# SBUF placement of the split operands: T1, gs0, the gbuf_x overlay and wc moved by spacer tensors in `layer`

A Trainium2 kernel in raw Bass, reviewed for correctness before it was run.

## The reference

~~~python
import numpy as np
import jax
import jax.numpy as jnp
def _softmax(x, axis=-1):
    return jax.nn.softmax(x, axis=axis)
def _gelu(x):
    return jax.nn.gelu(x, approximate=True)
def _silu(x):
    return jax.nn.silu(x)
def _sigmoid(x):
    return jax.nn.sigmoid(x)
def _layernorm(x, axis=-1, eps=1e-05):
    m = jnp.mean(x, axis=axis, keepdims=True)
    v = jnp.var(x, axis=axis, keepdims=True)
    return (x - m) / jnp.sqrt(v + eps)
def _scatter_add(tgt, idx, src, axis=0):
    return tgt.at[idx].add(src)
def _segment_sum(src, seg, n):
    return jax.ops.segment_sum(src, seg, n)
kernel_name = 'mk_cond_seq_d1_seqx_r2_598c37'
def setup_inputs(seed: int=0):
    np.random.seed(seed)
    _w = jnp.asarray
    def _rec_inputs():
        import jax
        import jax.numpy as jnp
        _rk = jax.random.key(seed)
        x = -0.0005207 + 1.001 * jax.random.normal(jax.random.fold_in(_rk, 1), (64, 128, 512), jnp.float32)
        _lenS = 128 - jax.random.randint(jax.random.fold_in(_rk, 7), (64,), 0, max(1, 128 // 4) + 1, jnp.int32)
        _lenS2 = 128 - jax.random.randint(jax.random.fold_in(_rk, 8), (64,), 0, max(1, 128 // 4) + 1, jnp.int32)
        itok_B_34_63 = jax.random.randint(jax.random.fold_in(_rk, 12), (64,), 34, 64, jnp.int32)
        fside_Bx16xSxS_0 = -1.47943e-05 + 1.00017 * jax.random.normal(jax.random.fold_in(_rk, 13), (64, 16, 128, 128), jnp.float32)
        _validS = jnp.arange(128)[None, :] < _lenS[:, None]
        _validS2 = jnp.arange(128)[None, :] < _lenS2[:, None]
        _causal = jnp.tril(jnp.ones((128, 128), dtype=bool))
        mask_Bx1xSxS_bk0 = jnp.logical_not(jnp.broadcast_to(_validS[:, None, None, :], (64, 1, 128, 128)))
        return (x, itok_B_34_63, fside_Bx16xSxS_0, mask_Bx1xSxS_bk0)
    x, itok_B_34_63, fside_Bx16xSxS_0, mask_Bx1xSxS_bk0 = _rec_inputs()
    def _L0_cond_setup():
        import jax, jax.numpy as jnp
        import numpy as np
        import math
        D_MODEL = 512
        N_HEAD = 16
        HEAD_DIM = D_MODEL // N_HEAD
        D_FF = 2048
        NUM_STEPS = 100.0
        RESCALE = 4000.0
        EPS = 1e-05
        def _sin_emb(t):
            half = D_MODEL // 2
            x = t.astype(jnp.float32) / NUM_STEPS * RESCALE
            freqs = jnp.exp(jnp.arange(half, dtype=jnp.float32) * (-math.log(10000.0) / (half - 1)))
            e = x[:, None] * freqs[None, :]
            return jnp.concatenate([jnp.sin(e), jnp.cos(e)], axis=-1)
        def _ln(x):
            m = jnp.mean(x, axis=-1, keepdims=True)
            v = jnp.var(x, axis=-1, keepdims=True)
            return (x - m) / jnp.sqrt(v + EPS)
        def _gelu2(x):
            return x * jax.nn.sigmoid(1.702 * x)
        key = jax.random.key(seed)
        ks = jax.random.split(key, 24)
        B, S, D, F = (4, 256, D_MODEL, D_FF)
        std = 0.02
        inp = {'src': jax.random.normal(ks[0], (B, S, D), dtype=jnp.float32), 'src_mask': jax.random.randint(ks[1], (B, 1, S, S), 0, 2).astype(bool), 'timestep': jax.random.randint(ks[2], (B,), 0, 100, dtype=jnp.int32), 'attention_bias': jax.random.normal(ks[3], (B, N_HEAD, S, S), dtype=jnp.float32), 'W_ada': jax.random.normal(ks[4], (D, 2 * D), dtype=jnp.float32) * std, 'b_ada': jnp.zeros((2 * D,), dtype=jnp.float32), 'Wq': jax.random.normal(ks[5], (D, D), dtype=jnp.float32) * std, 'bq': jnp.zeros((D,), dtype=jnp.float32), 'Wk': jax.random.normal(ks[6], (D, D), dtype=jnp.float32) * std, 'bk': jnp.zeros((D,), dtype=jnp.float32), 'Wv': jax.random.normal(ks[7], (D, D), dtype=jnp.float32) * std, 'bv': jnp.zeros((D,), dtype=jnp.float32), 'Wo': jax.random.normal(ks[8], (D, D), dtype=jnp.float32) * std, 'bo': jnp.zeros((D,), dtype=jnp.float32), 'W1': jax.random.normal(ks[9], (D, F), dtype=jnp.float32) * std, 'b1': jnp.zeros((F,), dtype=jnp.float32), 'W2': jax.random.normal(ks[10], (F, D), dtype=jnp.float32) * std, 'b2': jnp.zeros((D,), dtype=jnp.float32), 'g2': jnp.ones((D,), dtype=jnp.float32), 'beta2': jnp.zeros((D,), dtype=jnp.float32)}
        return inp
    _L0_cond_all = _L0_cond_setup()
    _L0_cond_in = {k: v for k, v in _L0_cond_all.items() if k in ('W_ada', 'b_ada', 'Wq', 'bq', 'Wk', 'bk', 'Wv', 'bv', 'Wo', 'bo', 'W1', 'b1', 'W2', 'b2', 'g2', 'beta2')}
    del _L0_cond_all
    return {'x': x, 'itok_B_34_63': itok_B_34_63, 'fside_Bx16xSxS_0': fside_Bx16xSxS_0, 'mask_Bx1xSxS_bk0': mask_Bx1xSxS_bk0, 'L0_cond_W_ada': _L0_cond_in['W_ada'], 'L0_cond_b_ada': _L0_cond_in['b_ada'], 'L0_cond_Wq': _L0_cond_in['Wq'], 'L0_cond_bq': _L0_cond_in['bq'], 'L0_cond_Wk': _L0_cond_in['Wk'], 'L0_cond_bk': _L0_cond_in['bk'], 'L0_cond_Wv': _L0_cond_in['Wv'], 'L0_cond_bv': _L0_cond_in['bv'], 'L0_cond_Wo': _L0_cond_in['Wo'], 'L0_cond_bo': _L0_cond_in['bo'], 'L0_cond_W1': _L0_cond_in['W1'], 'L0_cond_b1': _L0_cond_in['b1'], 'L0_cond_W2': _L0_cond_in['W2'], 'L0_cond_b2': _L0_cond_in['b2'], 'L0_cond_g2': _L0_cond_in['g2'], 'L0_cond_beta2': _L0_cond_in['beta2']}
def reference(x, itok_B_34_63, fside_Bx16xSxS_0, mask_Bx1xSxS_bk0, L0_cond_W_ada, L0_cond_b_ada, L0_cond_Wq, L0_cond_bq, L0_cond_Wk, L0_cond_bk, L0_cond_Wv, L0_cond_bv, L0_cond_Wo, L0_cond_bo, L0_cond_W1, L0_cond_b1, L0_cond_W2, L0_cond_b2, L0_cond_g2, L0_cond_beta2):
    import jax
    import jax.numpy as jnp
    def _L0_cond_ref(src, src_mask, timestep, attention_bias, W_ada, b_ada, Wq, bq, Wk, bk, Wv, bv, Wo, bo, W1, b1, W2, b2, g2, beta2):
        import jax, jax.numpy as jnp
        import numpy as np
        import math
        D_MODEL = 512
        N_HEAD = 16
        HEAD_DIM = D_MODEL // N_HEAD
        D_FF = 2048
        NUM_STEPS = 100.0
        RESCALE = 4000.0
        EPS = 1e-05
        def _sin_emb(t):
            half = D_MODEL // 2
            x = t.astype(jnp.float32) / NUM_STEPS * RESCALE
            freqs = jnp.exp(jnp.arange(half, dtype=jnp.float32) * (-math.log(10000.0) / (half - 1)))
            e = x[:, None] * freqs[None, :]
            return jnp.concatenate([jnp.sin(e), jnp.cos(e)], axis=-1)
        def _ln(x):
            m = jnp.mean(x, axis=-1, keepdims=True)
            v = jnp.var(x, axis=-1, keepdims=True)
            return (x - m) / jnp.sqrt(v + EPS)
        def _gelu2(x):
            return x * jax.nn.sigmoid(1.702 * x)
        B, S, D = src.shape
        emb = jax.nn.silu(_sin_emb(timestep)) @ W_ada + b_ada
        scale, shift = jnp.split(emb[:, None, :], 2, axis=-1)
        x = _ln(src) * (1.0 + scale) + shift
        q = (x @ Wq + bq).reshape(B, S, N_HEAD, HEAD_DIM).transpose(0, 2, 1, 3)
        k = (x @ Wk + bk).reshape(B, S, N_HEAD, HEAD_DIM).transpose(0, 2, 1, 3)
        v = (x @ Wv + bv).reshape(B, S, N_HEAD, HEAD_DIM).transpose(0, 2, 1, 3)
        scores = jnp.einsum('bhqd,bhkd->bhqk', q / math.sqrt(HEAD_DIM), k)
        scores = scores + attention_bias
        scores = jnp.where(src_mask, -jnp.inf, scores.astype(jnp.float32))
        probs = jax.nn.softmax(scores, axis=-1).astype(v.dtype)
        ctx = jnp.einsum('bhqk,bhkd->bhqd', probs, v)
        ctx = ctx.transpose(0, 2, 1, 3).reshape(B, S, D)
        x = x + (ctx @ Wo + bo)
        h = _ln(x) * g2 + beta2
        ff = _gelu2(h @ W1 + b1) @ W2 + b2
        return x + ff
    x = _L0_cond_ref(x, mask_Bx1xSxS_bk0, itok_B_34_63, fside_Bx16xSxS_0, L0_cond_W_ada, L0_cond_b_ada, L0_cond_Wq, L0_cond_bq, L0_cond_Wk, L0_cond_bk, L0_cond_Wv, L0_cond_bv, L0_cond_Wo, L0_cond_bo, L0_cond_W1, L0_cond_b1, L0_cond_W2, L0_cond_b2, L0_cond_g2, L0_cond_beta2)
    return x
_drawn_inputs = setup_inputs
def setup_inputs(seed=0):
    import zlib
    import numpy as np
    out = dict(_drawn_inputs(seed))
    spreads = {'L0_cond_b_ada': (0.0, 0.1),
     'L0_cond_bq': (0.0, 0.8),
     'L0_cond_bk': (0.0, 0.8),
     'L0_cond_bv': (0.0, 0.1),
     'L0_cond_bo': (0.0, 0.1),
     'L0_cond_b1': (0.0, 0.1),
     'L0_cond_b2': (0.0, 0.1),
     'L0_cond_g2': (1.0, 0.2),
     'L0_cond_beta2': (0.0, 0.36)}
    factors = {'L0_cond_Wq': 8.0, 'L0_cond_Wk': 8.0}
    for name, (base, spread) in spreads.items():
        noise = np.random.default_rng([zlib.crc32(name.encode()), seed]).standard_normal(out[name].shape)
        drawn = base * np.exp(spread * noise) if base else spread * noise
        out[name] = jnp.asarray(drawn.astype(out[name].dtype))
    for name, factor in factors.items():
        out[name] = (out[name] * factor).astype(out[name].dtype)
    return out
~~~

## The kernel before

This version passed the check below.

Parts that the change does not touch are left out, as marked.

~~~python
import math
from collections import namedtuple
from contextlib import ExitStack
import numpy as np
import concourse.bass as bass
from concourse import mybir
F32 = mybir.dt.float32
F32R = mybir.dt.float32r
I32 = mybir.dt.int32
U8 = mybir.dt.uint8
ACT = mybir.ActivationFunctionType
ALU = mybir.AluOpType
P = 128
EPS = 1e-5
NUM_STEPS, RESCALE = 100.0, 4000.0
LOWEST = -3.0e38
ROUND = 1.5 * 2.0**23
TWO_PI = 2.0 * math.pi
PI_A = 6.28125
PI_B = float(np.float32(np.round((TWO_PI - PI_A) * 2**20) / 2**20))
PI_C = TWO_PI - PI_A - PI_B
DMA = 16
# ... lines 23 to 44 left out
class FirstNorm:
    def __init__(self, nc, ctx, hold, x, ident, psX):
        sb = lambda name, shape, dt=F32: ctx.enter_context(nc.sbuf_tensor(name, shape, dt))
        sem = lambda name: hold.enter_context(nc.semaphore(name))
        B, _, DM = x.shape
# ... lines 50 to 108 left out
A_TYPE = ((4, 0, ALU.add, 3), (5, 4, ALU.subtract, 1), (6, 1, ALU.subtract, 0), (7, 2, ALU.subtract, 5))
B_TYPE = ((4, 0, ALU.subtract, 1), (5, 3, ALU.subtract, 4), (6, 3, ALU.subtract, 0), (7, 2, ALU.subtract, 5))
FACTOR = {1: (0, 0), 2: (1, 1), 3: (6, 2), 4: (2, 6), 5: (3, 3), 6: (4, 4), 7: (5, 5)}
RAW, COMBINED = slice(0, 3), slice(3, 7)
# ... lines 113 to 126 left out
class SecondNorm:
    def __init__(self, nc, ctx, hold, resid, ident, psX, NB, FF, r0, r, hTf, T):
        sb = lambda name, shape, dt=F32: ctx.enter_context(nc.sbuf_tensor(name, shape, dt))
        sem = lambda name: hold.enter_context(nc.semaphore(name))
        DM = resid.shape[2]
# ... lines 132 to 202 left out
class Weights:
    AT = (3, 4, 5, 6, 7, 1, 0, 2)
    def __init__(self, nc, hold, d, raw, wc, units):
        sem = lambda name: hold.enter_context(nc.semaphore(name))
        self.units, self.wc, self.raw = units, wc, raw
        self.rows1 = d["W1"].rearrange("(b c p) (a j f) -> p b a j c f", b=2, p=P, a=2, j=units)
        self.rows2 = d["W2"].rearrange("(a j p) (b n) -> a j p b n", a=2, p=P, b=2)
# ... lines 210 to 235 left out
    def high(self, act, m, piece):
        at_least(act, self.raw_in[self.place(m)], self.arrived(m))
        if piece:
            at_least(act, self.w_sums, m + 1)
        act.activation(self.wc[:, self.AT[m % self.units], 0, (RAW, COMBINED)[piece], :], self.of(m, piece), ACT.Copy).then_inc(self.w_hi, 1)
    def low(self, dve, m, piece):
        at_least(dve, self.w_hi, 2 * m + piece + 1)
        ops, at = (RAW, COMBINED)[piece], self.AT[m % self.units]
        dve.tensor_tensor(self.wc[:, at, 1, ops, :], self.of(m, piece), self.wc[:, at, 0, ops, :].bitcast(F32),
                          ALU.subtract).then_inc(self.w_ready, 1)
def setup_part(nc, block, hold, d, w, norm, ada_rows, bq_s, bk_c, bv_bc, raw_o, wo_in):
    B, DM = d["x"].shape[0], d["x"].shape[2]
    HALF, CH, HD = DM // 2, DM // P, DM // 16
    assert 2 * B == P
    ident = norm.ident
    with ExitStack() as ctx:
        sb = lambda name, shape, dt=F32: ctx.enter_context(nc.sbuf_tensor(name, shape, dt))
        sem = lambda name: hold.enter_context(nc.semaphore(name))
# ... lines 254 to 256 left out
        psB = [ctx.enter_context(nc.psum_tensor(f"psB{i}", [P, DM], F32)) for i in range(2)]
# ... lines 258 to 271 left out
        psT = ctx.enter_context(nc.psum_tensor("psT", [P, CH // 2, 2 * B], F32))
        psA = ctx.enter_context(nc.psum_tensor("psA", [B, 2, DM], F32))
# ... lines 274 to 443 left out
def attention_part(nc, block, hold, d, w, norm, ada_rows, resid, psD, bq_s, bk_c, bv_bc, raw_o, wo_in, second, weights):
    B, S, DM = d["x"].shape
    H = d["bias"].shape[1]
    HD, CH = DM // H, DM // P
    HG = P // HD
    G = H // HG
    PAIRS, UNROLL = B // 2, 4
    wq, wk, wv, wo = w
    with ExitStack() as ctx:
        sb = lambda name, shape, dt=F32: ctx.enter_context(nc.sbuf_tensor(name, shape, dt))
        sem = lambda name: hold.enter_context(nc.semaphore(name))
# ... lines 455 to 464 left out
        psS = [ctx.enter_context(nc.psum_tensor(f"psS{i}", [P, HG, S], F32)) for i in range(G)]
        psC = ctx.enter_context(nc.psum_tensor("psC", [P, G, P], F32))
# ... lines 467 to 915 left out
def feed_part(nc, block, hold, d, norm, weights, places, resid, gated, psX, out):
    B, S, DM = d["x"].shape
    NB, J, wc, T, b1_c, ident = norm.NB, weights.units, weights.wc, norm.T, norm.b1_c, norm.ident
    GROUPS = B // NB
    LAST, K, H = GROUPS - 1, GROUPS * J, 2 * P
    with ExitStack() as ctx:
        sem = lambda name: hold.enter_context(nc.semaphore(name))
        gu, s1p, (p1c, p5c), rd, gs, gbuf, gbuf_x, (c1, e2, e4, u2d, u3d, e5), b2_bc = places
        two = lambda t: t.rearrange("p (i n) -> p i n", i=2)
        bb = b2_bc
        bank = lambda name: ctx.enter_context(nc.psum_tensor(name, [P, 512], F32))
# ... lines 927 to 944 left out
        UP_ORDER = (1, 6, 7, 5, 2, 4, 3)
        ACC_ORDER = (1, 2, 4, 6, 7, 5, 3)
        DRAIN_ORDER, COPY_ORDER = (1, 6, 7, 5, 3), (2, 4)
# ... lines 948 to 986 left out
        def columns(k, s):
            return gbuf_x if fixed(k) and k == 1 else gbuf[s]
        def has(n, ahead):
            return not fixed(n) or n + ahead < GROUPS
        @block.sync
        def _(sp):
            def store_g(k, s):
                at_least(sp, g_sums, k + 1)
                sp.dma_start(gated_units[:, bass.ds(k, 1), 0:4 * H], gu[:, s, :, :].rearrange("p q n -> p (q n)").unsqueeze(1)).then_inc(g_out[s], DMA)
                sp.dma_start(gated_units[:, bass.ds(k, 1), 4 * H:], s1p[:, s % 2, :].unsqueeze(1)).then_inc(g_out[s], DMA)
            def load_g(k, s):
                t = columns(k, s)
# ... lines 999 to 1068 left out
        def _(pool):
            def c22_u4(k, s):
                at_least(pool, u3_ready, k + 1)
                at_least(pool, p5_copied, k + 1)
                pool.tensor_tensor(gu[:, s, 3, :], gu[:, s, 2, :], p5c[:, :], ALU.add).then_inc(c22_ready, 1)
                pool.tensor_tensor(gu[:, s, 0, :], gu[:, s, 0, :], p5c[:, :], ALU.add).then_inc(u4_ready, 1)
            def gather(k, s):
                at_least(pool, g1_done, k + 1)
                at_least(pool, g2_done, k + 1)
                at_least(pool, g_out[(s - 2) % 4], ((k - s) // 4 + (1 if s >= 2 else 0)) * 2 * DMA)
                pool.tensor_tensor(s1p[:, s % 2, :], gu[:, s, 0, :], gu[:, s, 3, :], ALU.add).then_inc(g_first, 1)
                at_least(pool, g_first, k + 1)
                pool.tensor_tensor(gu[:, s, 0, :], gu[:, s, 1, :], gu[:, s, 0, :], ALU.subtract).then_inc(g_sums, 1)
            def up(n, j, u, first):
                k = n * J + j
# ... lines 1084 to 1117 left out
            def finish(n, u, m):
                r11, r12, r21, r22 = quarters(u)
                to, by = ((r11, c1), (r11, e2), (u2d, e5), (r12, u2d), (r21, u3d), (r21, e4), (e5, u3d), (r22, e5))[m]
                at_least(pool, drained, n * 5 + 5)
                at_least(pool, copied, n * 2 + 2)
# ... lines 1123 to 1138 left out
            r11, r12, r21, r22 = quarters(LAST % 2)
            for m, (to, by) in enumerate(((r11, c1), (r11, e2), (r21, u3d), (r21, e4))):
                at_least(pool, drained, LAST * 5 + 3)
                at_least(pool, copied, LAST * 2 + 2)
# ... lines 1143 to 1145 left out
        def _(act):
# ... lines 1147 to 1154 left out
            def gate_first(k, j, s):
                at_least(act, c11_ready, k + 1)
                at_least(act, c12_ready, k + 1)
                act.activation(gu[:, s, 0:2, :], gu[:, s, 0:2, :], ACT.Gelu_apprx_sigmoid, bias=b1_c[:, j:j + 1]).then_inc(g1_done, 1)
            def gate_second(k, j, s):
                at_least(act, c21_ready, k + 1)
                act.activation(gu[:, s, 2:4, :], gu[:, s, 2:4, :], ACT.Gelu_apprx_sigmoid,
                               bias=b1_c[:, J + j:J + j + 1]).then_inc(g2_done, 1)
            def up(n, j, u, first):
# ... lines 1164 to 1207 left out
            def drain(n):
                for m, i in enumerate(COPY_ORDER):
                    at_least(act, acc_done, (n * J + (J - 1)) * 7 + (ACC_ORDER.index(i) + 1))
                    at_least(act, y_part, (n - 1) * 8 + (2, 6)[m])
                    act.activation((e2, e4)[m], two(acc[i]), ACT.Copy).then_inc(copied, 1)
            def down(n, j, u, first):
                k = n * J + j
# ... lines 1215 to 1223 left out
                weights.high(act, 1, piece)
            run(act, up, down, before_down)
        @block.vector
        def _(dve):
            def u2_u3(k, s):
                at_least(dve, g_out[s], (k - s) // 4 * 2 * DMA)
                at_least(dve, up_done, after(k, 6))
                at_least(dve, p1_copied, k + 1)
                dve.tensor_tensor(gu[:, s, 0, :], psU[6][:, 0:H], p1c[:, :], ALU.add).then_inc(u2_ready, 1)
                at_least(dve, up_done, after(k, 7))
                at_least(dve, u2_ready, k + 1)
                dve.tensor_tensor(gu[:, s, 2, :], psU[7][:, 0:H], gu[:, s, 0, :], ALU.add).then_inc(u3_ready, 1)
            def c11(k, s):
                at_least(dve, up_done, after(k, 2))
                dve.tensor_tensor(gu[:, s, 1, :], psU[2][:, 0:H], p1c[:, :], ALU.add).then_inc(c11_ready, 1)
            def c21(k, s):
                at_least(dve, up_done, after(k, 4))
                at_least(dve, c22_ready, k + 1)
                dve.tensor_tensor(gu[:, s, 2, :], psU[4][:, 0:H], gu[:, s, 2, :], ALU.add).then_inc(c21_ready, 1)
            def c12(k, s):
                at_least(dve, up_done, after(k, 3))
                at_least(dve, u4_ready, k + 1)
                dve.tensor_tensor(gu[:, s, 0, :], psU[3][:, 0:H], gu[:, s, 0, :], ALU.add).then_inc(c12_ready, 1)
            def early(n, j, u, first):
                if first:
                    if j == 2:
                        for b in range(2):
                            dve.wait_ge(norm.stored[b], B // 2 * DMA)
                    if j == 6:
                        norm.low(dve, n + 1, 1 - u, 0, 0)
                    if j == 7:
                        norm.low(dve, n + 1, 1 - u, 1, 0)
                elif has(n, 1):
                    if j == 0:
                        norm.normalize(dve, n + 1, 2)
                        norm.normalize(dve, n + 1, 3)
                    if j in (3, 4):
                        norm.low(dve, n + 1, 1 - u, 0, j - 3)
                    if j in (6, 7):
                        norm.low(dve, n + 1, 1 - u, 1, j - 6)
                if not first and has(n, 2) and j == 5:
                    norm.statistics(dve, n + 2, 0)
                    norm.statistics(dve, n + 2, 1)
                if fixed(n) and n == LAST:
                    if j == 7:
                        low(0, 0, 0)
            def late(n, j, u, first):
                if first:
                    if j == 6:
                        norm.low(dve, n + 1, 1 - u, 0, 1)
                if has(n, 2):
                    if first and j in (6, 7):
                        norm.statistics(dve, n + 2, 2 * (j - 6))
                        norm.statistics(dve, n + 2, 2 * (j - 6) + 1)
                    if not first and j in (5, 6):
                        norm.statistics(dve, n + 2, j - 3)
                    if j == (7 if first else 6):
                        norm.spread(dve, n + 2)
                    if not first and j == 7:
                        norm.normalize(dve, n + 2, 0)
                        norm.normalize(dve, n + 2, 1)
                if fixed(n) and n == LAST and j == 7:
                    low(0, 0, 1)
            def up(n, j, u, first):
                k = n * J + j
                if not (first and j == 0):
                    c21(k - 1, (j - 1) % 4)
                    c12(k - 1, (j - 1) % 4)
                early(n, j, u, first)
                u2_u3(k, j % 4)
                late(n, j, u, first)
                c11(k, j % 4)
                if first and j == 0:
                    norm.spread(dve, n + 1)
                if first and j == 1:
                    for b in range(NB):
                        norm.normalize(dve, n + 1, b)
                if first and j + 2 < J:
                    for piece in range(2):
                        weights.low(dve, j + 2, piece)
                if first and j == 7:
                    norm.low(dve, n + 1, 1 - u, 1, 1)
                    norm.normalize(dve, n + 2, 0)
                    norm.normalize(dve, n + 2, 1)
                if fixed(n) and n == LAST:
                    for m, piece in second_weights(j):
                        weights.low(dve, m, piece)
            def before_down():
                c21(K - 1, 3)
                c12(K - 1, 3)
                for piece in range(2):
                    low(1, 1, piece)
            def low(k, s, piece):
                t, ops = columns(k, s), (RAW, COMBINED)[piece]
                at_least(dve, s_hi, 2 * k + (piece + 1))
                dve.tensor_tensor(gs[s % 2][:, 1, ops, :], t[:, ops.start + 1:ops.stop + 1, :],
                                  gs[s % 2][:, 0, ops, :].bitcast(F32), ALU.subtract).then_inc(s_ready, 1)
            def drain(n, u, m):
                r12 = rd[u][:, 0:2, H:2 * H]
                bias = [bb[:, b * H:(b + 1) * H].unsqueeze(1).to_broadcast([P, 2, H]) for b in range(2)]
                if m == 0:
                    at_least(dve, rd_in[u], ((n - u) // 2 + 1) * DMA)
                    if fixed(n) and n == 0:
                        dve.wait_ge(bb_ready, 1)
                    at_least(dve, y_part, n * 8)
                i, to, by = ((1, c1, bias[0]), (6, u2d, c1), (7, u3d, u2d), (5, e5, bias[1]), (3, r12, r12))[m]
                at_least(dve, acc_done, (n * J + (J - 1)) * 7 + (ACC_ORDER.index(i) + 1))
                if i in (6, 7):
                    at_least(dve, drained, n * 5 + m)
                dve.tensor_tensor(to, two(acc[i]), by, ALU.add).then_inc(drained, 1)
            def down(n, j, u, first):
                k, last = n * J + j, j == J - 1
                if last:
                    for m in range(5):
                        drain(n, u, m)
                if has(n, 1) or j + 2 < J:
                    for piece in range(2):
                        low(k + 2, (j + 2) % 4, piece)
                if first:
                    for m, piece in late_weights(j):
                        weights.low(dve, m, piece)
            for piece in range(2):
                weights.low(dve, 1, piece)
            run(dve, up, down, before_down)
            r11, r12, r21, r22 = [rd[LAST % 2][:, 2 * a:2 * a + 2, b * H:(b + 1) * H] for a in range(2) for b in range(2)]
            for m, (to, by) in enumerate(((u2d, e5), (r12, u2d), (e5, u3d), (r22, e5))):
                at_least(dve, drained, LAST * 5 + 5)
                at_least(dve, last_dve, m)
                dve.tensor_tensor(to, to, by, ALU.add).then_inc(last_dve, 1)
        @block.tensor
        def _(pe):
            def three(out_ap, stat, moving, start, stop):
                (sh, sl), (mh, ml) = stat, moving
                pe.matmul(out_ap, sh, mh, start=start, stop=False)
                pe.matmul(out_ap, sh, ml, start=False, stop=False)
                return pe.matmul(out_ap, sl, mh, start=False, stop=stop)
            def product(i, j, u):
                a, b = FACTOR[i]
                for e in range(2):
                    last = three(psU[i][:, 0:H], [wc[:, weights.AT[j], h, a, e * P:(e + 1) * P] for h in range(2)],
                                 [T[u][:, h, b, e, :] for h in range(2)], e == 0, e == 1)
                last.then_inc(up_done, 1)
            def up(n, j, u, first):
                k = n * J + j
                freed = {1: (p5_copied, k), 6: (u2_ready, k), 7: (u3_ready, k), 5: (p1_copied, k + 1),
                         2: (c11_ready, k), 4: (c21_ready, k), 3: (c12_ready, k)}
                for i in UP_ORDER:
                    if i in (1, 6):
                        if first:
                            pe.wait_ge(weights.w_ready, 2 * j + (1 if i == 1 else 2))
                        if j == 0:
                            at_least(pe, norm.t_ready, n * 4 + (3 if i == 1 else 4))
                    at_least(pe, *freed[i])
                    if first and j == 0 and i == 3:
                        pe.wait_ge(norm.rows_ready, B)
                    if i == 2 and has(n, 1) and j in turns_at(first):
                        for half in range(2):
                            norm.transpose(pe, n + 1, turns_at(first).index(j), half)
                    product(i, j, u)
            def before_down():
                pass
            def down(n, j, u, first):
                k = n * J + j
                if first:
                    pe.wait_ge(weights.w_ready, 2 * J + 2 * j + 2)
                    if j == 0:
                        freed = {4: (u2_ready, K), 6: (u3_ready, K), 7: (p5_copied, K), 5: (c11_ready, K), 3: (c21_ready, K)}
                for i in ACC_ORDER:
                    if i == 1:
                        at_least(pe, s_ready, 2 * k + 1)
                    if i == 6:
                        at_least(pe, s_ready, 2 * k + 2)
                    if j == 0:
                        if not first:
                            if i in DRAIN_ORDER:
                                at_least(pe, drained, (n - 1) * 5 + (DRAIN_ORDER.index(i) + 1))
                            else:
                                at_least(pe, copied, (n - 1) * 2 + (COPY_ORDER.index(i) + 1))
                        elif i in freed:
                            pe.wait_ge(*freed[i])
                    a, b = FACTOR[i]
                    for half in range(2):
                        last = three(acc[i][:, half * H:(half + 1) * H], [gs[j % 2][:, h, a, half * P:(half + 1) * P] for h in range(2)],
                                     [wc[:, weights.AT[j], h, b, :] for h in range(2)], j == 0 and half == 0, j == J - 1 and half == 1)
                    last.then_inc(acc_done, 1)
            run(pe, up, down, before_down)
def layer(nc, d, out):
    B, S, DM = d["x"].shape
    CH, H = DM // P, d["bias"].shape[1]
    assert S == P and DM == 4 * P and H == 16 and B % 4 == 0
    resid = nc.dram_tensor("resid", [B, S, DM], F32, kind="Internal").ap()
    ada_rows = nc.dram_tensor("ada_rows", [B, 2 * DM], F32, kind="Internal").ap()
    gated = nc.dram_tensor("gated", [B // 4, 8, P, 10 * P], F32, kind="Internal").ap()
    with ExitStack() as hold, nc.Block() as block, ExitStack() as whole:
        shared = lambda name, shape, dt=F32: whole.enter_context(nc.sbuf_tensor(name, shape, dt))
        ident = shared("ident", [P, P])
        def at_once(*tensors):
            with ExitStack() as used:
                return [used.enter_context(nc.sbuf_tensor(name, shape, dt)) for name, shape, dt in tensors]
        eight = lambda name: (name, [P, 8, 2 * P], F32)
        T1, = at_once(("T1", [P, 2, 7, 2, 2 * P], F32R))
        raw_b, raw_c, raw_d = at_once(*(eight(f"raw1_{n}") for n in "bcd"))
        _, raw_a = at_once(("over_raws", [P, 24, 2 * P], F32), ("raw1_a", [P, 4, 2 * P], F32))
        _, _, r0 = at_once(eight("over_wo_hi"), eight("over_wo_lo"), ("r0", [P, 4, DM], F32))
        gs1, gbuf1, u2d, u3d, e5 = at_once(("gs1", [P, 2, 7, 2 * P], F32R), eight("gbuf1"),
                                           *((f"part_{n}", [P, 2, 2 * P], F32) for n in ("u2", "u3", "p5")))
        wo = [shared(f"wo_{part}", [P, CH, DM], F32R) for part in ("hi", "lo")]
        raw_o = shared("raw_o", [P, CH, DM])
        shared("end_T1", [P, 1024])
        turn = [whole.enter_context(nc.psum_tensor(f"turn{i}", [P, CH, P], F32)) for i in range(2)]
        w = at_once(*((f"w{n}_{part}", [P, CH, DM], F32R) for n in "qkv" for part in ("hi", "lo")))
        w = [w[0:2], w[2:4], w[4:6], wo]
        r, T0, hTf, b2_bc, p1c, p5c = at_once(("r", [P, 4, DM], F32), ("T0", [P, 2, 7, 2, 2 * P], F32R), eight("hTf"),
                                              ("b2_bc", [P, DM], F32), ("p1c", [P, 2 * P], F32), ("p5c", [P, 2 * P], F32))
        raw2_0, raw2_1, gs0, gbuf0, c1, e2, e4 = at_once(
            eight("raw2_0"), eight("raw2_1"), ("gs0", [P, 2, 7, 2 * P], F32R), eight("gbuf0"),
            *((f"part_{n}", [P, 2, 2 * P], F32) for n in ("c1", "p2", "p4")))
        _, gbuf_x = at_once(("over_gbuf0", [P, 9728], F32), eight("gbuf_x"))
        rd = at_once(*((f"rd{i}", [P, 4, DM], F32) for i in range(2)))
        shared("zone", [P, 12288])
        second = SecondNorm(nc, whole, hold, resid, ident, turn, 4, d["W1"].shape[1], r0, r, hTf, [T0, T1])
        _, wc, gu, s1p = at_once(("ahead_wc", [P, 8], F32), ("wc", [P, 8, 2, 7, 2 * P], F32R), ("gu", [P, 4, 4, 2 * P], F32), ("s1p", [P, 2, 2 * P], F32))
        halves = gu[:, :, :, :].rearrange("p (s t) q n -> p s (t q) n", s=2)
        places = (gu, s1p, (p1c, p5c), rd, [gs0, gs1], [gbuf0, halves[:, 1, :, :], halves[:, 0, :, :], gbuf1], gbuf_x,
                  [t[:, :, :] for t in (c1, e2, e4, u2d, u3d, e5)], b2_bc)
        with ExitStack() as ctx:
            sb = lambda name, shape, dt=F32: ctx.enter_context(nc.sbuf_tensor(name, shape, dt))
            bq_s, bk_c, bv_bc = sb("bq_s", [P, CH]), sb("bk_c", [P, CH]), sb("bv_bc", [P, DM])
            wo_in = hold.enter_context(nc.semaphore("wo_in"))
            psD = [ctx.enter_context(nc.psum_tensor("psD0", [P, DM], F32)), turn[1][:, :, :].rearrange("p c k -> p (c k)")]
            first = FirstNorm(nc, ctx, hold, d["x"], ident, turn[0])
            xin, adab = (t.rearrange("p (s n) -> p s n", s=8) for t in (
                first.xin[:, :, :, :].rearrange("p u b n -> p (u b n)"), first.adab[:, :, :].rearrange("p b n -> p (b n)")))
            second.turned_early = [xin, adab]
            raws = [(raw_a[:, :, :], first.xn[:, :, :].rearrange("p b (s n) -> p (b s) n", n=2 * P))]
            raws += [slots(t) for t in (raw_d, xin, adab, raw_b, raw_c, raw2_0, raw2_1)]
            weights = Weights(nc, hold, d, raws, wc, 8)
            setup_part(nc, block, hold, d, w, first, ada_rows, bq_s, bk_c, bv_bc, raw_o, wo_in)
            attention_part(nc, block, hold, d, w, first, ada_rows, resid, psD, bq_s, bk_c, bv_bc, raw_o, wo_in, second, weights)
        feed_part(nc, block, hold, d, second, weights, places, resid, gated, turn, out)
_INS = {"x": "x", "t": "itok_B_34_63", "bias": "fside_Bx16xSxS_0", "mask": "mask_Bx1xSxS_bk0"} | {
    n: f"L0_cond_{n}" for n in ("W_ada", "b_ada", "Wq", "bq", "Wk", "bk", "Wv", "bv", "Wo", "bo",
                                "W1", "b1", "W2", "b2", "g2", "beta2")}
def kernel(**inputs):
    import concourse.bacc as bacc
    from concourse.bass_utils import run_bass_kernel_spmd
    nc = bacc.Bacc("TRN2", target_bir_lowering=False, num_devices=1)
    arrays, d = {}, {}
    for short, name in _INS.items():
        a = np.ascontiguousarray(inputs[name])
        arrays[f"in_{short}"] = a
    half = arrays["in_x"].shape[2] // 2
    arrays["in_freqs"] = np.exp(np.arange(half, dtype=np.float32) * np.float32(-math.log(10000.0) / (half - 1)))
    for name, a in arrays.items():
        d[name[3:]] = nc.dram_tensor(name, a.shape, mybir.dt.from_np(a.dtype), kind="ExternalInput").ap()
    out = nc.dram_tensor("out", arrays["in_x"].shape, F32, kind="ExternalOutput").ap()
    layer(nc, d, out)
    r = run_bass_kernel_spmd(nc, [arrays], core_ids=[0])
    return r.results[0]["out"]
~~~

## The change

The change moves the float32r operand tensors T1, gs0 and wc to new SBUF offsets. It puts 32-word spacers in front of them (`over_T1`, `over_gs0`, a larger `ahead_wc`). `end_T1` grows to 1056 words so that the reserved region still covers T1, and `over_gbuf0` grows to 9760 words so that gbuf_x still begins where gbuf0 ends. The instruction streams, semaphores and arithmetic stay as they were.

~~~diff
--- before.py
+++ after.py
@@ -1420,30 +1420,30 @@
         def at_once(*tensors):
             with ExitStack() as used:
                 return [used.enter_context(nc.sbuf_tensor(name, shape, dt)) for name, shape, dt in tensors]
         eight = lambda name: (name, [P, 8, 2 * P], F32)
-        T1, = at_once(("T1", [P, 2, 7, 2, 2 * P], F32R))
+        _, T1 = at_once(("over_T1", [P, 32], F32), ("T1", [P, 2, 7, 2, 2 * P], F32R))
         raw_b, raw_c, raw_d = at_once(*(eight(f"raw1_{n}") for n in "bcd"))
         _, raw_a = at_once(("over_raws", [P, 24, 2 * P], F32), ("raw1_a", [P, 4, 2 * P], F32))
         _, _, r0 = at_once(eight("over_wo_hi"), eight("over_wo_lo"), ("r0", [P, 4, DM], F32))
         gs1, gbuf1, u2d, u3d, e5 = at_once(("gs1", [P, 2, 7, 2 * P], F32R), eight("gbuf1"),
                                            *((f"part_{n}", [P, 2, 2 * P], F32) for n in ("u2", "u3", "p5")))
         wo = [shared(f"wo_{part}", [P, CH, DM], F32R) for part in ("hi", "lo")]
         raw_o = shared("raw_o", [P, CH, DM])
-        shared("end_T1", [P, 1024])
+        shared("end_T1", [P, 1056])
         turn = [whole.enter_context(nc.psum_tensor(f"turn{i}", [P, CH, P], F32)) for i in range(2)]
         w = at_once(*((f"w{n}_{part}", [P, CH, DM], F32R) for n in "qkv" for part in ("hi", "lo")))
         w = [w[0:2], w[2:4], w[4:6], wo]
         r, T0, hTf, b2_bc, p1c, p5c = at_once(("r", [P, 4, DM], F32), ("T0", [P, 2, 7, 2, 2 * P], F32R), eight("hTf"),
                                               ("b2_bc", [P, DM], F32), ("p1c", [P, 2 * P], F32), ("p5c", [P, 2 * P], F32))
-        raw2_0, raw2_1, gs0, gbuf0, c1, e2, e4 = at_once(
-            eight("raw2_0"), eight("raw2_1"), ("gs0", [P, 2, 7, 2 * P], F32R), eight("gbuf0"),
+        raw2_0, raw2_1, _, gs0, gbuf0, c1, e2, e4 = at_once(
+            eight("raw2_0"), eight("raw2_1"), ("over_gs0", [P, 32], F32), ("gs0", [P, 2, 7, 2 * P], F32R), eight("gbuf0"),
             *((f"part_{n}", [P, 2, 2 * P], F32) for n in ("c1", "p2", "p4")))
-        _, gbuf_x = at_once(("over_gbuf0", [P, 9728], F32), eight("gbuf_x"))
+        _, gbuf_x = at_once(("over_gbuf0", [P, 9760], F32), eight("gbuf_x"))
         rd = at_once(*((f"rd{i}", [P, 4, DM], F32) for i in range(2)))
         shared("zone", [P, 12288])
         second = SecondNorm(nc, whole, hold, resid, ident, turn, 4, d["W1"].shape[1], r0, r, hTf, [T0, T1])
-        _, wc, gu, s1p = at_once(("ahead_wc", [P, 8], F32), ("wc", [P, 8, 2, 7, 2 * P], F32R), ("gu", [P, 4, 4, 2 * P], F32), ("s1p", [P, 2, 2 * P], F32))
+        _, wc, gu, s1p = at_once(("ahead_wc", [P, 40], F32), ("wc", [P, 8, 2, 7, 2 * P], F32R), ("gu", [P, 4, 4, 2 * P], F32), ("s1p", [P, 2, 2 * P], F32))
         halves = gu[:, :, :, :].rearrange("p (s t) q n -> p s (t q) n", s=2)
         places = (gu, s1p, (p1c, p5c), rd, [gs0, gs1], [gbuf0, halves[:, 1, :, :], halves[:, 0, :, :], gbuf1], gbuf_x,
                   [t[:, :, :] for t in (c1, e2, e4, u2d, u3d, e5)], b2_bc)
         with ExitStack() as ctx:
~~~

## The check

The check is the build for the chip, then a run in the instruction-level simulator with its race detector on. The run must end, and the outputs must be finite and agree with the reference within bounds. The ways it can end:

A. it passes
B. a data race: two accesses to the same memory (SBUF, PSUM or DRAM) that nothing orders, a PSUM bank conflict among them
C. a semaphore race: a wait that different increments can meet, or an increment or clear that is not ordered with a wait and can change what the wait sees
D. deadlock or hang: instructions wait on each other for ever, whether the build finds the cycle, the simulator stops, or the run times out
E. NaN or inf turns up in an output or on the way
F. wrong values: finite, but they differ from the reference by more than the check allows
G. a read of memory that was never written or still holds another tile's data, or an access out of bounds
H. the build refuses the kernel: no space, an operand or instruction that the hardware rules do not allow, or a check of the builder such as low-precision accumulation
I. the chip stops the program with an error

## The review, before the run

Only addresses change. No wait, increment, shape or dtype moves, so the review is a recount of the overlays in fp32 words per partition. `at_once` frees its tensors on return, so each list starts again at the current base. Two lists are therefore safe against each other only by arithmetic or by existing waits.

**First region (base 128, after `ident`).** T1 is 2·7·2·256 = 7168 words and now occupies 160..7328. The persistent tensors are wo at 128..4224, raw_o to 6272, and `end_T1` of 1056 words to 7328. T1 still fits and does not reach the zone. The gs1, gbuf1, u2d, u3d, e5 list ends at 7296, inside the region. T1 lies 32 words differently against gs1 and the raws. Most waits there are in omitted lines, so this carries a small doubt.

**Zone (12288 words, offsets from its start).** The list r, T0, hTf, b2_bc, p1c, p5c is unchanged:
- r is 0..2048, T0 is 2048..9216, hTf is 9216..11264.
- b2_bc is 11264..11776, p1c is 11776..12032, p5c is 12032..12288.

The second list before the change:
- gs0 was 4096..7680 and gbuf0 was 7680..9728.
- c1, e2 and e4 filled 9728..11264, ending exactly where b2_bc begins.
- gbuf_x was 9728..11776, ending exactly where p1c begins.

After the change:
- gs0 is 4128..7712 and gbuf0 is 7712..9760.
- c1 is 9760..10272, e2 is 10272..10784 and e4 is 10784..11296.
- gbuf_x is 9760..11808.

The total still fits the zone, so the builder has no reason to object. But e4 now covers the first 32 words of b2_bc, and gbuf_x covers the first 32 words of p1c. Neither pair shared bytes before, so nothing was written to order them.

**gbuf_x against p1c.** `columns` uses gbuf_x only for the fixed k == 1, so that unit need not wait for gu slots 2 and 3. The load therefore appears meant to run during the last group's up phase. There p1c is refilled for every k (`p1_copied`) and DVE reads it in `u2_u3` and `c11`. The load's own waits are omitted. Unless it is issued after the last `c11`, its DMA write is unordered with those accesses.

**e4 against b2_bc.** The shown lines settle this one.
- ACT runs `act.activation((e2, e4)[m], two(acc[i]), ACT.Copy)` after only `acc_done` for acc[4] and `y_part` of group n-1.
- DVE's first drain step reads `bb[:, 0:H]` into c1 after acc[1], `rd_in`, `y_part` and, for n = 0, `bb_ready`.
- ACT does not wait on `drained`, and PE reaches acc[4] without waiting for this group's DVE drain.
- ACT's write and DVE's read of words 11264..11296 are therefore unordered in each group.

Even with lucky timing, the first e4 copy overwrites b2 columns 0..31. On a chip, group 1 would then add a stale partial product as bias. Finite wrong values would follow there.

**Other places.** rd is 0..4096 and gs0 starts at 4128, so they are disjoint. raw2_0 and raw2_1 do not move within the zone. wc moves 32 words against the attention buffers, because `ahead_wc` goes from 8 to 40. Early weight units could touch a live buffer there, but those sizes are hidden. The wc/gu/s1p list ends at 19616 + 40 + 28672 + 4096 + 512 = 52936 words. The Trainium skill's SBUF page gives about 208 KiB usable, or 53248 words, so it fits. The attention allocations start 32 words higher and their end is unseen, which leaves a slight space risk. All starts remain 4-byte aligned. Semaphore counts, PSUM use and numerics are untouched.

**Least trusted place:** the tail of the list ending in `part_p4`, together with `("over_gbuf0", [P, 9760], F32)`, against the unshifted b2_bc and p1c.

A 3%, B 83%, C 1%, D 1%, E 1%, F 6%, G 2%, H 3%, I 0%.

Forecast: B

## The result

The version failed with a data race.

~~~text
RaceCondition: Single-core race (core 0)
WRITE(gbuf_x) without proper synchronization with prior op READ(p1c) which is DVE instruction #2513, but this WRITE is only synchronized with DVE instructions through #2507.
Prior Instruction I-13074 : DVE TensorTensor wait:S[p1_copied]>=128 out=[dt.float32@gu_set+3072:[[4096, 128], [1, 256]]] in=[dt.float32@up2_set:[[512, 128], [1, 256]], dt.float32@p1c_set:[[256, 128], [1, 256]]] op=AluOpType.add  update:S[u2_ready]++1
Current Instruction I-10126 :  PL TensorTensor wait:S[s_part]>=2 out=[dt.float32@gbuf_x_set+1792:[[2048, 128], [1, 256]]] in=[dt.float32@gbuf_x_set+512:[[2048, 128], [1, 256]], dt.float32@gbuf_x_set+1280:[[2048, 128], [1, 256]]] op=AluOpType.subtract  update:S[s_sums]++1
~~~

## The repair

A later version passed the same check. Against the failing version:

~~~diff
--- before.py
+++ after.py
@@ -1427,28 +1427,28 @@
         _, _, r0 = at_once(eight("over_wo_hi"), eight("over_wo_lo"), ("r0", [P, 4, DM], F32))
         gs1, gbuf1, u2d, u3d, e5 = at_once(("gs1", [P, 2, 7, 2 * P], F32R), eight("gbuf1"),
                                            *((f"part_{n}", [P, 2, 2 * P], F32) for n in ("u2", "u3", "p5")))
         wo = [shared(f"wo_{part}", [P, CH, DM], F32R) for part in ("hi", "lo")]
         raw_o = shared("raw_o", [P, CH, DM])
         shared("end_T1", [P, 1056])
         turn = [whole.enter_context(nc.psum_tensor(f"turn{i}", [P, CH, P], F32)) for i in range(2)]
         w = at_once(*((f"w{n}_{part}", [P, CH, DM], F32R) for n in "qkv" for part in ("hi", "lo")))
         w = [w[0:2], w[2:4], w[4:6], wo]
-        r, T0, hTf, b2_bc, p1c, p5c = at_once(("r", [P, 4, DM], F32), ("T0", [P, 2, 7, 2, 2 * P], F32R), eight("hTf"),
+        r, T0, hTf, _, b2_bc, p1c, p5c = at_once(("r", [P, 4, DM], F32), ("T0", [P, 2, 7, 2, 2 * P], F32R), eight("hTf"), ("over_b2", [P, 32], F32),
                                               ("b2_bc", [P, DM], F32), ("p1c", [P, 2 * P], F32), ("p5c", [P, 2 * P], F32))
         raw2_0, raw2_1, _, gs0, gbuf0, c1, e2, e4 = at_once(
             eight("raw2_0"), eight("raw2_1"), ("over_gs0", [P, 32], F32), ("gs0", [P, 2, 7, 2 * P], F32R), eight("gbuf0"),
             *((f"part_{n}", [P, 2, 2 * P], F32) for n in ("c1", "p2", "p4")))
         _, gbuf_x = at_once(("over_gbuf0", [P, 9760], F32), eight("gbuf_x"))
         rd = at_once(*((f"rd{i}", [P, 4, DM], F32) for i in range(2)))
-        shared("zone", [P, 12288])
+        shared("zone", [P, 12320])
         second = SecondNorm(nc, whole, hold, resid, ident, turn, 4, d["W1"].shape[1], r0, r, hTf, [T0, T1])
-        _, wc, gu, s1p = at_once(("ahead_wc", [P, 40], F32), ("wc", [P, 8, 2, 7, 2 * P], F32R), ("gu", [P, 4, 4, 2 * P], F32), ("s1p", [P, 2, 2 * P], F32))
+        _, wc, gu, s1p = at_once(("ahead_wc", [P, 8], F32), ("wc", [P, 8, 2, 7, 2 * P], F32R), ("gu", [P, 4, 4, 2 * P], F32), ("s1p", [P, 2, 2 * P], F32))
         halves = gu[:, :, :, :].rearrange("p (s t) q n -> p s (t q) n", s=2)
         places = (gu, s1p, (p1c, p5c), rd, [gs0, gs1], [gbuf0, halves[:, 1, :, :], halves[:, 0, :, :], gbuf1], gbuf_x,
                   [t[:, :, :] for t in (c1, e2, e4, u2d, u3d, e5)], b2_bc)
         with ExitStack() as ctx:
             sb = lambda name, shape, dt=F32: ctx.enter_context(nc.sbuf_tensor(name, shape, dt))
             bq_s, bk_c, bv_bc = sb("bq_s", [P, CH]), sb("bk_c", [P, CH]), sb("bv_bc", [P, DM])
             wo_in = hold.enter_context(nc.semaphore("wo_in"))
             psD = [ctx.enter_context(nc.psum_tensor("psD0", [P, DM], F32)), turn[1][:, :, :].rearrange("p c k -> p (c k)")]
             first = FirstNorm(nc, ctx, hold, d["x"], ident, turn[0])
~~~

## Which parts matter

Each of these was run through the same check:

- only the part of the repair at lines 1436 to 1436 (from `r, T0, hTf, b2_bc, p1c, p5c = at_once(("r", [P, 4, DM], F32), ("T0", [`) of the failing version: read memory that it had not written, or went out of bounds ("RuntimeError: Attempt to read data for sbuf tensor st2 (id: 52) accessed memory that's potentially conflicting with /   - p5c (line 1422, ")
- only the part of the repair at lines 1443 to 1445 (from `shared("zone", [P, 12288])`) of the failing version: failed with a data race, as before

## Why

The change slid one overlay list by 32 words but left the list it lies over in place. All offsets below are fp32 words per partition from the start of `zone`.

`at_once` frees its tensors on return. The two lists therefore start at the same base and share bytes wherever their ranges meet. In the failing version:

- r is 0..2048, T0 2048..9216, hTf 9216..11264, b2_bc 11264..11776, p1c 11776..12032 and p5c 12032..12288.
- `("over_gbuf0", [P, 9760], F32)` puts gbuf_x at 9760..11808. Before the change it was 9728..11776 and ended exactly where p1c begins.

The last 32 words of gbuf_x are now the first 32 words of p1c. gbuf_x has eight slots of 256 words, and the shared words lie in slot 7, which starts at +1792.

The message names that slot. The Pool instruction writes `gbuf_x_set+1792` as the difference of +512 and +1280, so slot 7 is slot 2 minus slot 5. The tuple `(7, 2, ALU.subtract, 5)` found in both `A_TYPE` and `B_TYPE` has the same form.

The DVE instruction is the first add of `u2_u3`, which updates `u2_ready`. Its wait is `p1_copied` >= 128 and the code waits for `k + 1`, so k = 127. That is the last unit, since K = 16·8. The output offset 3072 is `gu[:, 3, 0, :]`, which agrees with 127 % 4 = 3.

`columns` uses gbuf_x only for the fixed k == 1 of the down phase. Pool may form that unit's combinations while the last up unit still runs. Pool's write was ordered only after DVE instruction #2507, and the read is #2513. Before the change no such order was needed, because the two tensors did not meet.

The repair restores the old abutment without adding a wait. `("over_b2", [P, 32], F32)` moves b2_bc to 11296..11808, p1c to 11808..12064 and p5c to 12064..12320. gbuf_x now ends where p1c begins. This is a cure: the two tensors share no bytes.

p5c then reaches 12320, past a zone of 12288, so `shared("zone", [P, 12320])` has to follow. The part runs agree:

- The spacer alone lets p5c run 32 words past the reservation, and the simulator objects to a read of `st2` conflicting with p5c.
- Lines 1443 to 1445 alone leave the race as it was.

Both places are needed.

Taking `ahead_wc` back from 40 to 8 has no part in the p1c overlap. With the zone 32 words larger, it leaves wc at the same absolute address and puts it back at its earlier offset from the buffers allocated after `zone`. No run separates it from the zone line, so whether 40 would also have passed is not settled.

A second overlap follows from the same arithmetic. e4 moved to 10784..11296 and covers the first 32 words of b2_bc. By the shown lines, ACT's copy into e4 and DVE's read of `bias[0]` in the same group's `drain` have no order. No message shown reports this pair; the one printed is for gbuf_x. The same spacer removes it, because b2_bc then begins at 11296.

## On a chip

Yes, by the code: the two tensors share 32 words of SBUF per partition, so if Pool's slot 7 result lands after p1c is filled for that unit and before DVE reads it, the first 32 columns of that add are wrong. The Trainium skill's architecture page ("The Big Picture") calls unsynchronised access by independent engines to the same memory a real hazard. Whether chip timing would hit this window is not shown; the e4 copy over b2_bc would also spoil the bias of later groups if b2_bc is loaded only once (not run).

## The review in hindsight

The review was right. The deciding step was to write out both zone lists in words, before and after, and see that c1, e2, e4 and gbuf_x had moved while "b2_bc and p1c" had not. It named the pair in the message and the line that made it.

There are flaws in the details. It took the writer to be the load: "its DMA write is unordered with those accesses." The `gated` unit is `10 * P` = 1280 words, five slots of 256, while the overlap is in the last 32 words of slot 7. The load of one stored unit, into slots 6 and 1 to 4 of gbuf_x, does not get there. The tuple `(7, 2, ALU.subtract, 5)`, which combines the other eight-slot tensors, hinted at a computed write.

It rested its certainty on e4 against b2_bc. The shown lines bear that overlap out, but the tool reported the other pair first.

The space total, "19616 + 40 + 28672 + 4096 + 512 = 52936 words", leaves out whatever `SecondNorm` allocates between `zone` and the wc list. That "it fits" was therefore not established, with only about 270 words of margin. The run got past the build, so nothing came of it.

## What to carry to other kernels

When tensors share memory by hand-placed offsets, a shift of one list has to be checked against every other list over the same base: recompute each start and end before and after, and look for pairs that now meet and did not before, such as those that used to abut exactly. Such pairs may have nothing that orders them, and then even 32 words of overlap is a race. When the lower list is moved to match, grow the reservation too if it no longer covers the list's end, or the tail runs into the next tensor. Find the instruction that writes the overlapping words, not merely one that writes the tensor.
